# Edge tail mix product rebuilt from high and low parts, with earlier prefetches, a lighter receiver split and a rebalanced node loop

A Trainium2 kernel in raw Bass, reviewed for correctness before it was run.

## The reference

~~~python
import numpy as np
import jax
import jax.numpy as jnp
def _softmax(x, axis=-1):
    return jax.nn.softmax(x, axis=axis)
def _gelu(x):
    return jax.nn.gelu(x, approximate=True)
def _silu(x):
    return jax.nn.silu(x)
def _sigmoid(x):
    return jax.nn.sigmoid(x)
def _layernorm(x, axis=-1, eps=1e-05):
    m = jnp.mean(x, axis=axis, keepdims=True)
    v = jnp.var(x, axis=axis, keepdims=True)
    return (x - m) / jnp.sqrt(v + eps)
def _scatter_add(tgt, idx, src, axis=0):
    return tgt.at[idx].add(src)
def _segment_sum(src, seg, n):
    return jax.ops.segment_sum(src, seg, n)
kernel_name = 'mk_gnn_resnorm_d2_gnn_r64_eb349b'
def setup_inputs(seed: int=0):
    np.random.seed(seed)
    _w = jnp.asarray
    def _rec_inputs():
        import jax
        import jax.numpy as jnp
        _gk = jax.random.key(seed)
        x = -0.0003713 + 1 * jax.random.normal(jax.random.fold_in(_gk, 1), (50000, 256), jnp.float32)
        src = jax.random.randint(jax.random.fold_in(_gk, 2), (12500,), 0, 50000, jnp.int32)
        dst = jnp.minimum((50000 * jax.random.uniform(jax.random.fold_in(_gk, 3), (12500,)) ** 2.0).astype(jnp.int32), 49999)
        _o = jnp.argsort(dst, stable=True)
        src = src[_o]
        dst = dst[_o]
        edge_attr_64 = -8.4373e-05 + 1.00001 * jax.random.normal(jax.random.fold_in(_gk, 12), (12500, 64), jnp.float32)
        edge_weight = jax.random.uniform(jax.random.fold_in(_gk, 14), (12500,), jnp.float32, 0.0, 0.999998)
        node_type_100 = jax.random.randint(jax.random.fold_in(_gk, 15), (50000,), 0, 100, jnp.int32)
        return (x, src, dst, edge_attr_64, edge_weight, node_type_100)
    x, src, dst, edge_attr_64, edge_weight, node_type_100 = _rec_inputs()
    def _L0_gnn_setup():
        import jax, jax.numpy as jnp
        import numpy as np
        N = 50000
        M = 12500
        H = 8
        DK = 32
        DV = 32
        DE = 256
        INV_SQRT_DK = float(1.0 / np.sqrt(DK))
        key = jax.random.key(seed)
        k0, k1, k2, k3 = jax.random.split(key, 4)
        x = jax.random.normal(k0, (N, DE), dtype=jnp.float32)
        edge_index = jax.random.randint(k1, (2, M), 0, N, dtype=jnp.int64)
        qkv_out = (2 * DK + DV) * H
        W_qkv = jax.random.normal(k2, (qkv_out, DE), dtype=jnp.float32) / np.sqrt(DE).astype(np.float32)
        b_qkv = jnp.zeros((qkv_out,), dtype=jnp.float32)
        W_ff = jax.random.normal(k3, (DE, DV * H), dtype=jnp.float32) / np.sqrt(DV * H).astype(np.float32)
        b_ff = jnp.zeros((DE,), dtype=jnp.float32)
        return {'x': x, 'edge_index': edge_index, 'W_qkv': W_qkv, 'b_qkv': b_qkv, 'W_ff': W_ff, 'b_ff': b_ff}
    _L0_gnn_all = _L0_gnn_setup()
    _L0_gnn_in = {k: v for k, v in _L0_gnn_all.items() if k in ('W_qkv', 'b_qkv', 'W_ff', 'b_ff')}
    del _L0_gnn_all
    def _L1_gnn_setup():
        import jax, jax.numpy as jnp
        import numpy as np
        N = 50000
        E = 12500
        C = 256
        RBF = 64
        NUM_SPECIES = 100
        CUTOFF = 5.0
        key = jax.random.key(seed)
        ks = jax.random.split(key, 10)
        node_z = jax.random.randint(ks[0], (N,), 0, NUM_SPECIES)
        node_feats = jax.random.normal(ks[1], (N, C), dtype=jnp.float32)
        senders = jax.random.randint(ks[2], (E,), 0, N)
        receivers = jnp.sort(jax.random.randint(ks[3], (E,), 0, N))
        edge_weight = jax.random.uniform(ks[4], (E,), dtype=jnp.float32)
        edge_feats = jax.random.normal(ks[5], (E, RBF), dtype=jnp.float32)
        embed_table = jax.random.normal(ks[6], (NUM_SPECIES, C), dtype=jnp.float32)
        lim_dp = float(np.sqrt(6.0 / (RBF + C)))
        W_dist = jax.random.uniform(ks[7], (RBF, C), minval=-lim_dp, maxval=lim_dp, dtype=jnp.float32)
        b_dist = jnp.zeros((C,), dtype=jnp.float32)
        lim_cb = float(np.sqrt(6.0 / (2 * C + C)))
        W_comb = jax.random.uniform(ks[8], (2 * C, C), minval=-lim_cb, maxval=lim_cb, dtype=jnp.float32)
        b_comb = jnp.zeros((C,), dtype=jnp.float32)
        return {'node_z': node_z, 'node_feats': node_feats, 'senders': senders, 'receivers': receivers, 'edge_weight': edge_weight, 'edge_feats': edge_feats, 'embed_table': embed_table, 'W_dist': W_dist, 'b_dist': b_dist, 'W_comb': W_comb, 'b_comb': b_comb}
    _L1_gnn_all = _L1_gnn_setup()
    _L1_gnn_in = {k: v for k, v in _L1_gnn_all.items() if k in ('embed_table', 'W_dist', 'b_dist', 'W_comb', 'b_comb')}
    del _L1_gnn_all
    return {'x': x, 'src': src, 'dst': dst, 'edge_attr_64': edge_attr_64, 'edge_weight': edge_weight, 'node_type_100': node_type_100, 'L0_gnn_W_qkv': _L0_gnn_in['W_qkv'], 'L0_gnn_b_qkv': _L0_gnn_in['b_qkv'], 'L0_gnn_W_ff': _L0_gnn_in['W_ff'], 'L0_gnn_b_ff': _L0_gnn_in['b_ff'], 'L1_gnn_embed_table': _L1_gnn_in['embed_table'], 'L1_gnn_W_dist': _L1_gnn_in['W_dist'], 'L1_gnn_b_dist': _L1_gnn_in['b_dist'], 'L1_gnn_W_comb': _L1_gnn_in['W_comb'], 'L1_gnn_b_comb': _L1_gnn_in['b_comb']}
def reference(x, src, dst, edge_attr_64, edge_weight, node_type_100, L0_gnn_W_qkv, L0_gnn_b_qkv, L0_gnn_W_ff, L0_gnn_b_ff, L1_gnn_embed_table, L1_gnn_W_dist, L1_gnn_b_dist, L1_gnn_W_comb, L1_gnn_b_comb):
    import jax
    import jax.numpy as jnp
    def _L0_gnn_ref(x, edge_index, W_qkv, b_qkv, W_ff, b_ff):
        import jax, jax.numpy as jnp
        import numpy as np
        N = 50000
        M = 12500
        H = 8
        DK = 32
        DV = 32
        DE = 256
        INV_SQRT_DK = float(1.0 / np.sqrt(DK))
        senders, receivers = (edge_index[0], edge_index[1])
        qkv = x @ W_qkv.T + b_qkv
        Q = qkv[:, :DK * H].reshape(N, H, DK)
        K = qkv[:, DK * H:2 * DK * H].reshape(N, H, DK)
        V = qkv[:, 2 * DK * H:].reshape(N, H, DV)
        att = jnp.einsum('mhd,mhd->mh', Q[receivers], K[senders]) * INV_SQRT_DK
        seg_max = jax.ops.segment_max(att, receivers, num_segments=N)
        e = jnp.exp(att - jax.lax.stop_gradient(seg_max)[receivers])
        denom = jax.ops.segment_sum(e, receivers, num_segments=N)[receivers]
        attention = jnp.where(denom > 0, e / denom, jnp.zeros_like(e))
        out = jax.ops.segment_sum(attention[:, :, None] * V[senders], receivers, num_segments=N)
        return out.reshape(N, H * DV) @ W_ff.T + b_ff
    def _L1_gnn_ref(node_z, node_feats, senders, receivers, edge_weight, edge_feats, embed_table, W_dist, b_dist, W_comb, b_comb):
        import jax, jax.numpy as jnp
        import numpy as np
        N = 50000
        E = 12500
        C = 256
        RBF = 64
        NUM_SPECIES = 100
        CUTOFF = 5.0
        cut = 0.5 * (jnp.cos(edge_weight * jnp.pi / CUTOFF) + 1.0)
        cut = cut * (edge_weight < CUTOFF).astype(jnp.float32)
        W = (edge_feats @ W_dist + b_dist) * cut[:, None]
        x_j = embed_table[node_z][senders]
        msgs = x_j * W
        agg = jax.ops.segment_sum(msgs, receivers, num_segments=node_feats.shape[0])
        out = jnp.concatenate([node_feats, agg], axis=1) @ W_comb + b_comb
        return out
    edge_index = jnp.stack([src, dst])
    x = _layernorm(x + _L0_gnn_ref(x, edge_index, L0_gnn_W_qkv, L0_gnn_b_qkv, L0_gnn_W_ff, L0_gnn_b_ff), axis=-1)
    x = _layernorm(x + _L1_gnn_ref(node_type_100, x, src, dst, edge_weight, edge_attr_64, L1_gnn_embed_table, L1_gnn_W_dist, L1_gnn_b_dist, L1_gnn_W_comb, L1_gnn_b_comb), axis=-1)
    return x
_drawn_inputs = setup_inputs
def setup_inputs(seed=0):
    import zlib
    import numpy as np
    out = dict(_drawn_inputs(seed))
    spreads = {'L0_gnn_b_qkv': (0.0, 0.296),
     'L0_gnn_b_ff': (0.0, 0.1),
     'L1_gnn_b_dist': (0.0, 0.324),
     'L1_gnn_b_comb': (0.0, 0.1)}
    factors = {'edge_weight': 8.0}
    for name, (base, spread) in spreads.items():
        noise = np.random.default_rng([zlib.crc32(name.encode()), seed]).standard_normal(out[name].shape)
        drawn = base * np.exp(spread * noise) if base else spread * noise
        out[name] = jnp.asarray(drawn.astype(out[name].dtype))
    for name, factor in factors.items():
        out[name] = (out[name] * factor).astype(out[name].dtype)
    return out
~~~

## The kernel before

This version passed the check below.

Parts that the change does not touch are left out, as marked.

~~~python
from contextlib import ExitStack
import concourse.bass as bass
from concourse import mybir
import numpy as np
P = 128
ALU = mybir.AluOpType
ACT = mybir.ActivationFunctionType
AX = mybir.AxisListType
F32 = mybir.dt.float32
BF16 = mybir.dt.bfloat16
I32 = mybir.dt.int32
F32R = mybir.dt.float32r
EPS = 1e-5
FAR = 1.0e30
SKIP = float(1 << 20)
CUTOFF = 5.0
def after(eng, sem, count):
    if count > 0:
        eng.wait_ge(sem, count)
def build(nc, x, src, dst, attr, weight, ntype, w_qkv, b_qkv, w_ff, b_ff, table, w_dist, b_dist, w_comb, b_comb, out):
    N, D = x.shape
    E, RBF = attr.shape
    SPECIES = table.shape[0]
    DC = D // P
    HD = 32
    HPC = P // HD
    SCALE = float(1.0 / np.sqrt(HD))
    ROWS = 4
    STEP = P * ROWS
    SLOTS = 4
    G = -(-N // STEP)
    REST = N - (G - 1) * STEP
    REST_J = 3
    REST_P = REST // REST_J
    assert REST_P * REST_J == REST and REST_P % 16 == 0 and REST_P <= P and G % 2 == 0
    EB = 2 * P
    B = -(-E // EB)
    T = 2 * B
    FULL_T, REST_E = divmod(E, P)
    TL = 7
    NCH = T // TL
    CH = TL * P
    H8 = D // HD
    RC = NCH * H8
    assert NCH * TL == T and RC <= P
    CHUNKS = 10
    CHUNK = E // CHUNKS
    assert CHUNK * CHUNKS == E
    assert T == FULL_T + 1 and B % 2 == 1 and T <= P
    LEAD = 9
    AFTER = LEAD + B
    ctx = ExitStack()
    def sb(name, shape, dt=F32):
        return ctx.enter_context(nc.sbuf_tensor(name, shape, dt))
    def sem(name):
        return ctx.enter_context(nc.semaphore(name))
    def sems(name):
        return [sem(f"{name}{i}") for i in range(2)]
    ps = ctx.enter_context(nc.psum_tensor("ps", [P, 8, 512], F32))
# ... lines 60 to 78 left out
    w_raw = raw.enter_context(nc.sbuf_tensor("w_raw", [P, 3 * DC + DC, D], F32))
# ... lines 80 to 105 left out
    zT = whole.enter_context(nc.sbuf_tensor("zT", [P, 2, DC, ROWS * P], F32))
# ... lines 107 to 132 left out
    def so(name, shape, dt=F32):
        return sorting.enter_context(nc.sbuf_tensor(name, shape, dt))
# ... lines 135 to 147 left out
    def sx(name, shape, dt=F32):
        return softmax.enter_context(nc.sbuf_tensor(name, shape, dt))
# ... lines 150 to 153 left out
    def lp(name, shape, dt=F32):
        return last_pass.enter_context(nc.sbuf_tensor(name, shape, dt))
# ... lines 156 to 158 left out
    emb, msg = (lp(n, [P, 2, EB]) for n in ("emb", "msg"))
    ev, num, zeT = (lp(n, [P, 2, 2, EB]) for n in ("ev", "num", "zeT"))
    agg = lp("agg", [P, 3, 2, EB])
    est = lp("est", [P, 2, 6])
    emv = lp("emv", [P, 2, 2])
    esd1, er1, ess, esd2, er2 = (lp(n, [P, 2]) for n in ("esd1", "er1", "ess", "esd2", "er2"))
    t2 = lp("t2", [P, 2, D])
    ye, oe = (lp(n, [P, 2, 2, D]) for n in ("ye", "oe"))
    ejunk = lp("ejunk", [P, 2, D])
    last_pass.close()
    xs, xd = (sb(n, [P, 2, 2, D]) for n in ("xs", "xd"))
    xs_hi, xs_lo, xd_hi, xd_lo = (sb(n, [P, 2, EB], F32R) for n in ("xs_hi", "xs_lo", "xd_hi", "xd_lo"))
    xdT, vT = (sb(n, [P, 2, 2, EB]) for n in ("xdT", "vT"))
    qr, kr = (sb(n, [P, 2, EB]) for n in ("qr", "kr"))
    prod = sb("prod", [P, 2 * D])
    rest = sb("rest", [P, 13 * D])
    s_w = sem("weights_landed")
    s_rows = sem("edge_rows_landed")
    s_pad = sem("pads_set")
    s_const = sem("constants_set")
    s_lane = sem("lane_ready")
    s_id = sem("ident_ready")
    s_wchain = sem("weight_arithmetic")
    s_cm = sem("column_mean_ready")
    s_wready = sem("mix_weights_ready")
# ... lines 184 to 268 left out
    STEPS = ("flag0", "flag1", "flags", "running_maximum", "chunk_maximum", "flag_rows", "link0", "link1", "link2", "links", "far_links",
# ... lines 270 to 285 left out
    e_atc = sem("attributes_scaled")
    e_atp = sem("attributes_transposed")
    e_atT = sem("attributes_copied")
    e_hot = sem("onehot_ready")
    e_embp = sem("embedding_product")
    e_emb = sem("embedding_copied")
    e_wdp = sem("filter_product")
    e_msg = sem("messages_ready")
    e_agg = sem("aggregate_ready")
    e_ffp = sem("ff_product")
    e_z = sem("edge_z_ready")
    e_zp = sem("edge_z_transposed")
    e_st = sem("edge_stats")
    e_mv = sem("edge_moments")
    e_s1 = sem("edge_std1")
    e_r1 = sem("edge_rstd1")
    e_mixp = sem("mix_product")
    e_aggp = sem("aggregate_product")
    e_t2 = sem("aggregate_term_copied")
    e_y = sem("edge_y_ready")
    e_ss = sem("edge_squares_summed")
    e_s2 = sem("edge_std2")
    e_r2 = sem("edge_rstd2")
    e_oe = sem("edge_output_ready")
    src_o = nc.dram_tensor("src_o", [E], I32).ap()
    dst_o = nc.dram_tensor("dst_o", [E], I32).ap()
    weight_o = nc.dram_tensor("weight_o", [E], F32).ap()
    attr_o = nc.dram_tensor("attr_o", [E, RBF], F32).ap()
    type_rows = nc.dram_tensor("type_rows", [T * P], F32).ap()
    xd_o = nc.dram_tensor("xd_o", [B, P, 2 * EB], F32).ap()
    v_o = nc.dram_tensor("v_o", [B, P, 2 * EB], F32).ap()
    a_o = nc.dram_tensor("a_o", [H8, T * P], F32).ap()
    same_o = nc.dram_tensor("same_o", [T * P], F32).ap()
# ... lines 319 to 322 left out
    o_rest = out[(G - 1) * STEP:N, :].rearrange("(p j) d -> p (j d)", j=REST_J)
    attr_blocks = attr_o[0:(B - 1) * EB, :].rearrange("(b t p) r -> b p t r", t=2, p=P)
    ntype_rows = ntype.rearrange("(n a) -> n a", a=1)
    def inside(g):
        return 0 <= g < G
    def size(g):
        return (REST_P, REST_J) if g == G - 1 else (P, ROWS)
    def half(g, j):
        return 2 + (2 * g + j // 2) % 3
    def relaxed(g):
        return g >= AFTER
    def split(g):
        return 2 if relaxed(g + 1) else 3
    def within(b):
        return 0 <= b < B
    def in_parts(g):
        return within(g - LEAD)
    def lows(g):
        return DC * min(max(g - LEAD, 0), B)
    def flat(a):
        return a.rearrange("p c n -> p (c n)")
    def own(eng, passed):
        eng.sem_inc(passed, 1)
    A, AB, C = 5, slice(5, 7), 7
    @block.sync
    def _(sp):
# ... lines 349 to 396 left out
        def attributes():
            with sp.If(sp.value_load(unsorted[0:1, 0:1], min_val=0, max_val=E) < 2):
                sp.dma_start(attr_o, attr).then_inc(o_attr, 16)
        def row(a, lo, hi):
            return a[lo:hi].rearrange("(a n) -> a n", a=1)
        def chunk_load(t):
# ... lines 403 to 410 left out
        def keep_values(b):
            par = b % 2
            sp.wait_ge(e_v, 2 * (b + 1))
            sp.dma_start(v_o[b], flat(vT[:, par])).then_inc(e_vo[par], 16)
        def keep_receivers(b):
            par = b % 2
            sp.wait_ge(e_xdc, b + 1)
            sp.dma_start(xd_o[b], flat(xdT[:, par])).then_inc(e_xdo[par], 16)
        def same_store(t):
            sp.wait_ge(c_mask, 1)
            sp.dma_start(row(same_o, CH * t, CH * (t + 1)), same_c[H8 * t:H8 * t + 1, :]).then_inc(c_same, 16)
        type_blocks = type_rows.rearrange("(b n) -> b n", n=EB)
        def type_load(n):
            par = n % 2
            after(sp, e_hot, n - 1)
            sp.dma_start(tybc[:, par, :], type_blocks[n:n + 1, :].to_broadcast([P, EB])).then_inc(e_tb[par], 16)
        def attribute_load(n):
            par = n % 2
            after(sp, e_atc, 3 * (n - 1))
# ... lines 430 to 434 left out
        def value_load(n):
            par = n % 2
            after(sp, e_ev, n - 1)
            sp.dma_start(flat(v2[:, par]), v_o[n]).then_inc(l_ev[par], 16)
        def attention_load(n):
            par = n % 2
            after(sp, e_ev, n - 1)
            for q in range(HPC):
                sp.dma_start(abc[q * HD:(q + 1) * HD, par],
                             a_o[q:H8:HPC, EB * n:EB * (n + 1)].rearrange("(a c) n -> a c n", a=1).to_broadcast([HD, DC, EB])).then_inc(l_ev[par], 16)
        def same_load(n):
            par = n % 2
            after(sp, e_agg, 2 * (n - 1))
            sp.dma_start(sbc[:, par, :], row(same_o, EB * n, EB * (n + 1)).to_broadcast([P, EB])).then_inc(l_s[par], 16)
        def receiver_load(n):
            par = n % 2
            after(sp, e_z, 2 * (n - 1))
            sp.dma_start(flat(xd2[:, par]), xd_o[n]).then_inc(l_x[par], 16)
        sp.wait_ge(o_done, 1)
        sp.wait_ge(o_copied, 16 * 3)
        for g in range(G):
# ... lines 456 to 474 left out
                    same_store(t + (g - AFTER - 2) * (NCH // 2))
            if g == AFTER + 27:
                sp.wait_ge(c_step, step["attention"])
                sp.dma_start(a_o.rearrange("h (t j) -> t h j", t=NCH), a_c[:]).then_inc(c_out, 16)
            if g == AFTER + 28:
                for par in range(2):
                    n = len(range(par, B, 2))
                    sp.wait_ge(e_xdo[par], 16 * n)
                    sp.wait_ge(e_vo[par], 16 * n)
                sp.wait_ge(c_same, 16 * NCH)
                sp.wait_ge(o_attr, 16)
            if g == AFTER + 29 or g == AFTER + 30:
                sp.wait_ge(c_out, 16)
                value_load(g - AFTER - 29)
                attention_load(g - AFTER - 29)
            if g == AFTER + 31 or g == AFTER + 32:
                n = g - AFTER - 31
                same_load(n)
                receiver_load(n)
                attribute_load(n)
            if g == AFTER + 34:
                sp.wait_ge(s_tyc, 1)
                sp.dma_start(type_rows.rearrange("(t p) -> t p", p=P), ty_rows[:]).then_inc(s_tys, 16)
            if g == AFTER + 36:
                sp.wait_ge(s_tys, 16)
                type_load(0)
                type_load(1)
        for g in range(G - 3, G):
            store(g)
        for i in range(-1, B):
            if 2 <= i + 3 < B:
                type_load(i + 3)
                attribute_load(i + 3)
            if 2 <= i + 2 < B:
                value_load(i + 2)
                attention_load(i + 2)
            if 2 <= i + 1 < B:
                same_load(i + 1)
            if 2 <= i < B:
                receiver_load(i)
# ... lines 515 to 517 left out
    def _(pool):
# ... lines 519 to 531 left out
        def move(t, e0):
            own(pool, s_pool_passed)
            for to, a in ((m_rank, rank_i), (m_src, s_src), (m_dst, s_dst), (m_wgt, s_wgt)):
                pool.tensor_copy(to[:], a[:, t:t + 1] if isinstance(t, int) else a[:, bass.ds(t, 1)]).then_inc(q_col, 1)
            pool.dma_start(m_attr[:], attr[e0:e0 + P, :] if isinstance(t, int) else attr[bass.ds(e0, P), :]).then_inc(q_attr, 16)
            pool.wait_ge(q_col, 4 * (t + 1))
            own(pool, s_pool_passed)
            pool.wait_ge(q_attr, 16 * (t + 1))
            own(pool, s_pool_passed)
            for to, a in ((src_o.rearrange("(n a) -> n a", a=1), m_src), (dst_o.rearrange("(n a) -> n a", a=1), m_dst),
                          (weight_o.rearrange("(n a) -> n a", a=1), m_wgt), (attr_o, m_attr)):
                pool.indirect_dma_start(to, bass.IndirectOffsetOnAxis(m_rank[:], 0), a[:], None,
                                        bounds_check=E - 1, oob_is_err=False).then_inc(q_out, 16)
            pool.wait_ge(q_out, 64 * (t + 1))
        pool.wait_ge(o_flag, 1)
# ... lines 547 to 567 left out
        def z_add(g):
# ... lines 569 to 575 left out
            pool.tensor_tensor(z, xx, bb, ALU.add).then_inc(n_z, 1)
        def final(g):
            q = g % SLOTS
            np_, nj = size(g)
# ... lines 580 to 589 left out
            after(pool, e_xdp, n - 1)
            for t in range(2):
                pool.indirect_dma_start(xd[:, par, t, :], None, x, bass.IndirectOffsetOnAxis(idx[:, n, 2 + t:3 + t], 0)).then_inc(e_g[par], 16)
            after(pool, e_xsp, n - 1)
            for t in range(2):
                pool.indirect_dma_start(xs[:, par, t, :], None, x, bass.IndirectOffsetOnAxis(idx[:, n, t:t + 1], 0)).then_inc(e_g[par], 16)
        def weigh(n):
            par = n % 2
            pool.wait_ge(l_ev[par], 80 * (n // 2 + 1))
            after(pool, e_num, 2 * (n - 1))
            after(pool, e_z, 2 * (n - 1))
            pool.tensor_tensor(ev[:, par], abc[:, par], v2[:, par], ALU.mult).then_inc(e_ev, 1)
        def scatter(n):
            par = n % 2
            pool.wait_ge(e_oe, 2 * (n + 1))
            for t in range(2):
                pool.indirect_dma_start(out, bass.IndirectOffsetOnAxis(idx[:, n, 4 + t:5 + t], 0), oe[:, par, t, :], None,
                                        bounds_check=N - 1, oob_is_err=False).then_inc(e_sc[par], 16)
        pool.iota(lane_i[:], [[0, 1]], base=0, channel_multiplier=1).then_inc(s_lane, 1)
        pool.wait_ge(s_w1, 16 * 4)
        for g in range(3):
            z_add(g)
        for g in range(G):
            if g == LEAD - 3:
                pool.wait_ge(s_idx, 1)
# ... lines 615 to 629 left out
                pool.tensor_scalar(neg_a[:], same_c[:], FAR, -FAR, ALU.mult, ALU.add).then_inc(c_neg, 1)
            if g == AFTER + 2:
                pool.wait_ge(c_mask, 2)
                pool.tensor_scalar(neg_b[:], next_c[:], FAR, -FAR, ALU.mult, ALU.add).then_inc(c_neg, 1)
            if g == AFTER + 5:
                pool.wait_ge(c_mask, 3)
                pool.wait_ge(c_step, step["running_maximum"])
                pool.tensor_scalar(neg_a[:], first_c[:], FAR, -FAR, ALU.mult, ALU.add).then_inc(c_neg, 1)
            if g == AFTER + 6:
                pool.wait_ge(c_mask, 4)
                pool.wait_ge(c_step, step["chunk_maximum"])
                pool.tensor_scalar(neg_b[:], last_c[:], FAR, -FAR, ALU.mult, ALU.add).then_inc(c_neg, 1)
            if g == AFTER + 33:
                pool.wait_ge(n_ty, 16 * T)
                pool.tensor_copy(tyf[:], ty[:, :, 0]).then_inc(n_tf, 1)
        final(G - 2)
        final(G - 1)
        pool.wait_ge(c_step, step["attention"])
        pool.wait_ge(c_out, 16)
        pool.wait_ge(c_same, 16 * NCH)
        for i in range(-1, B + 4):
            if i == 4:
                for q in range(SLOTS):
                    pool.wait_ge(n_out[q], 16 * len(range(q, G, SLOTS)))
            if within(i - 4):
                scatter(i - 4)
            if within(i + 1):
                weigh(i + 1)
        for par in range(2):
            pool.wait_ge(e_sc[par], 32 * len(range(par, B, 2)))
    @block.tensor
    def _(pe):
        mm = pe.matmul
        pe.wait_ge(s_id, 1)
        pe.wait_ge(s_wchain, 7)
        for k in range(DC):
            last = mm(ps[:, 3, 0:D], ones_mean[:], wc[:, k, :], start=k == 0, stop=k == DC - 1)
        last.then_inc(s_cm, 1)
        def x_transposes(g):
            q = g % SLOTS
            np_, nj = size(g)
# ... lines 671 to 710 left out
        def columns(n):
# ... lines 712 to 722 left out
            last.then_inc(e_xsp, 1)
        def edge_product(to, hi, lo, o):
            for t in range(2):
                e = t * P
# ... lines 727 to 732 left out
        def q_product(b):
            pe.wait_ge(e_xdh, b + 1)
            pe.wait_ge(e_xdl, b + 1)
            after(pe, e_q, b)
            edge_product(bank(C), xd_hi, xd_lo, 0).then_inc(e_qp, 1)
        def k_product(b):
            pe.wait_ge(e_xsh, b + 1)
            pe.wait_ge(e_xsl, b + 1)
            pe.wait_ge(e_xdc, b + 1)
            edge_product(bank(A), xs_hi, xs_lo, D).then_inc(e_kp, 1)
        def v_product(b):
            to = bank(A + 1)
# ... lines 745 to 768 left out
        def carry_columns(n):
            pe.wait_ge(c_step, step["sum_carries" if n else "maximum_carries"])
            for k in range(2):
                last = mm(ps[0:RC, C, 3 * P + k:3 * P + k + 1], cr[0:1, k, :], one_col[0:1, :], start=True, stop=True)
# ... lines 773 to 777 left out
        FF, ZP, MIX, AGG, AT, EMB, WD = (0, 1), 2, 3, 4, 5, 6, 7
# ... lines 779 to 786 left out
        def z_rows(n):
            par = n % 2
            pe.wait_ge(e_z, 2 * (n + 1))
            after(pe, e_st, n)
            for t in range(2):
                for c in range(DC):
                    last = pe.transpose(bank(ZP)[:, t, c * P:(c + 1) * P], zeT[:, par, c, t * P:(t + 1) * P], ident[:])
            last.then_inc(e_zp, 1)
        def rows_product(to, cols_of, weights, bias):
            for t in range(2):
                if bias:
                    mm(to[:, t, :], ones_r[:], b_rows[:, 2, :], start=True, stop=False)
                for k in range(DC):
                    last = mm(to[:, t, :], cols_of[:, k, t * P:(t + 1) * P], weights[:, k, :], start=k == 0 and not bias, stop=k == DC - 1)
            return last
        def mix(n):
            after(pe, e_y, 2 * n)
            rows_product(bank(MIX), zeT[:, n % 2], w_mix, False).then_inc(e_mixp, 1)
        def aggregate(n):
            pe.wait_ge(e_agg, 2 * (n + 1))
            after(pe, e_t2, n)
            rows_product(bank(AGG), agg[:, n % 3], wc[:, DC:2 * DC, :], True).then_inc(e_aggp, 1)
        def attribute_columns(n):
            pe.wait_ge(e_atc, 3 * (n + 1))
            after(pe, e_atT, n)
            for t in range(2):
                last = pe.transpose(ps[0:RBF + 1, AT, t * P:(t + 1) * P], atc[:, t, :], ident[:])
            last.then_inc(e_atp, 1)
        def embedding(n):
            pe.wait_ge(e_hot, n + 1)
# ... lines 817 to 830 left out
        pe.wait_ge(s_hs, 5)
        mm(ps[0:1, 4, 0:1], descents[:], one_col[0:T, :], start=True, stop=True).then_inc(o_sum, 1)
        pe.wait_ge(s_wready, 2)
        pe.wait_ge(o_flag, 1)
        for g in range(G):
# ... lines 836 to 867 left out
            z_product(g, 1)
        pe.wait_ge(c_out, 16)
        pe.wait_ge(c_same, 16 * NCH)
        pe.wait_ge(s_tyc, 1)
# ... lines 872 to 891 left out
    def _(act):
# ... lines 893 to 898 left out
        def std1(g):
# ... lines 900 to 903 left out
            act.activation(sd1[0:np_, q, 0:nj], mv[0:np_, q, 0:nj, 1], ACT.Sqrt, bias=eps_col[0:np_, :]).then_inc(n_s1, 1)
        def squares(g, h):
            q = g % SLOTS
            np_, nj = size(g)
# ... lines 908 to 912 left out
            last.then_inc(n_ss, 1)
        def std2(g):
            q = g % SLOTS
            np_, nj = size(g)
            act.wait_ge(n_ss, 2 * (g + 1))
            after(act, n_r2, g - SLOTS + 1)
            act.activation(sd2[0:np_, q, 0:nj], ss[0:np_, q, 0:nj], ACT.Sqrt, bias=eps_col[0:np_, :]).then_inc(n_s2, 1)
        def final(g):
            q = g % SLOTS
            np_, nj = size(g)
# ... lines 923 to 928 left out
        def weight_copies(k):
            act.wait_ge(s_wtp, 8 * k + 4)
            act.activation(w_hi[:, k, 0:2 * D], ps[:, A, :], ACT.Copy).then_inc(s_wtc, 1)
            act.wait_ge(s_wtp, 8 * k + 8)
            act.activation(w_hi[:, k, 2 * D:3 * D], ps[:, A + 1, 0:D], ACT.Copy).then_inc(s_wtc, 1)
            act.activation(wff[:, k, :], ps[:, A + 1, D:2 * D], ACT.Copy).then_inc(s_wtc, 1)
        def parts(n):
            par = n % 2
            act.wait_ge(e_xdp, n + 1)
            after(act, e_qp, n)
            act.activation(flat(xd_hi), ps[:, A, :], ACT.Copy).then_inc(e_xdh, 1)
            after(act, e_xdo[par], 16 * (n // 2))
            act.activation(flat(xdT[:, par]), ps[:, A, :], ACT.Copy).then_inc(e_xdc, 1)
            act.wait_ge(e_xsp, n + 1)
            after(act, e_vp, n)
            act.activation(flat(xs_hi), ps[:, A + 1, :], ACT.Copy).then_inc(e_xsh, 1)
        def q_copy(b):
            act.wait_ge(e_qp, b + 1)
            after(act, e_prod, b)
            act.activation(flat(qr), ps[:, C, :], ACT.Copy).then_inc(e_q, 1)
        def v_copy(b):
            par = b % 2
            act.wait_ge(e_vp, b + 1)
            after(act, e_vo[par], 16 * (b // 2))
            for c in range(2):
                act.activation(vT[:, par, c, :], bank(A + 1)[:, c, :], ACT.Identity, bias=bqkv[:, 4 + c:5 + c]).then_inc(e_v, 1)
        def scaled(n):
            par = n % 2
            act.wait_ge(e_at[par], 16 * (n // 2 + (2 if n == B - 1 else 1)))
            after(act, e_atp, n)
            for t in range(2):
                act.activation(atc[:, t, 0:RBF], at[:, par, t, :], ACT.Copy, scale=cut[:, n, t:t + 1]).then_inc(e_atc, 1)
            act.activation(atc[:, :, RBF], cut[:, n, 0:2], ACT.Copy).then_inc(e_atc, 1)
        def attribute_copy(n):
            act.wait_ge(e_atp, n + 1)
            after(act, e_wdp, n)
            act.activation(atT[:], ps[0:RBF + 1, 5, 0:EB], ACT.Copy).then_inc(e_atT, 1)
        def embedding_copy(n):
            act.wait_ge(e_embp, n + 1)
            after(act, e_msg, n)
            act.activation(flat(emb), ps[:, 6, :], ACT.Copy).then_inc(e_emb, 1)
        def edge_std1(n):
            act.wait_ge(e_mv, 2 * (n + 1))
            after(act, e_r1, n)
            act.activation(esd1[:], emv[:, :, 1], ACT.Sqrt, bias=eps_col[:]).then_inc(e_s1, 1)
        def agg_term(n):
            act.wait_ge(e_aggp, n + 1)
            after(act, e_y, 2 * n)
            act.activation(flat(t2), ps[:, 4, :], ACT.Copy).then_inc(e_t2, 1)
        def edge_squares(n):
            par = n % 2
            act.wait_ge(e_y, 2 * (n + 1))
            after(act, e_s2, n)
            for t in range(2):
                last = act.activation(ejunk[:, t, :], ye[:, par, t, :], ACT.Square, scale=float(D ** -0.5), accum_out=ess[:, t:t + 1])
            last.then_inc(e_ss, 1)
            act.wait_ge(e_ss, n + 1)
            after(act, e_r2, n)
            act.activation(esd2[:], ess[:], ACT.Sqrt, bias=eps_col[:]).then_inc(e_s2, 1)
        def edge_final(n):
# ... lines 989 to 991 left out
            for t in range(2):
                act.activation(oe[:, par, t, :], ye[:, par, t, :], ACT.Copy, scale=er2[:, t:t + 1]).then_inc(e_oe, 1)
        act.wait_ge(s_w1, 16 * 4)
        zT_copy(0)
        std1(0)
        for g in range(G):
            b = g - LEAD
            if inside(g + 1):
                std1(g + 1)
            if within(b):
                parts(b)
            if inside(g - 1):
                squares(g - 1, 0)
            if relaxed(g):
                final(g - 2)
                if inside(g + 1):
                    zT_copy(g + 1)
                squares(g - 1, 1)
                std2(g - 1)
            else:
                if inside(g - 1):
                    squares(g - 1, 1)
                    std2(g - 1)
                if inside(g + 1):
                    zT_copy(g + 1)
                if inside(g - 2):
                    final(g - 2)
            if g == 5:
                act.wait_ge(s_echain, 7)
                act.activation(ct[:, 3, :], ct[:, 2, :], ACT.Sin, bias=half_pi[:], scale=-float(np.pi) / CUTOFF).then_inc(s_sin, 1)
            if g == 6 or g == 7:
                weight_copies(g - 6)
            if g == 3:
                act.wait_ge(s_wready, 2)
                for k in range(DC):
                    act.activation(mix_hi[:, k, :], w_mix[:, k, :], ACT.Copy).then_inc(s_mix, 1)
            if within(b):
                q_copy(b)
                v_copy(b)
# ... lines 1031 to 1033 left out
            if g == AFTER + 33:
                act.wait_ge(s_tyt, 1)
                act.activation(ty_rows[:], ps[0:T, A, 0:P], ACT.Copy).then_inc(s_tyc, 1)
        squares(G - 1, 0)
        final(G - 2)
        squares(G - 1, 1)
        std2(G - 1)
        final(G - 1)
        act.wait_ge(c_out, 16)
        act.wait_ge(c_same, 16 * NCH)
        scaled(0)
        for i in range(-1, B + 3):
            if within(i + 1):
                attribute_copy(i + 1)
            if within(i + 2):
                scaled(i + 2)
            if within(i - 3):
                edge_final(i - 3)
            if within(i - 2):
                edge_std1(i - 2)
                agg_term(i - 2)
            if within(i + 1):
                embedding_copy(i + 1)
            if within(i - 2):
                edge_squares(i - 2)
    @block.vector
    def _(dve):
        dve.memset(half_pi[:], float(np.pi) / 2).then_inc(s_hs, 1)
        dve.memset(eps_col[:], EPS).then_inc(s_hs, 1)
        dve.memset(one_col[:], 1.0).then_inc(s_hs, 1)
        dve.memset(b_rows[:].bitcast(F32), 0.0).then_inc(s_hs, 1)
# ... lines 1065 to 1077 left out
        for c in range(2 * DC):
            dve.tensor_scalar(wc[:, c, :], wc[:, c, :], wc_mean[:, c:c + 1], None, ALU.subtract).then_inc(s_wchain, 1)
        dve.tensor_scalar(bc[:], bc[:], bc_mean[:], None, ALU.subtract).then_inc(s_wchain, 1)
        dve.wait_ge(s_wchain, 7)
        dve.wait_ge(o_rows, 16 * 4)
# ... lines 1083 to 1086 left out
        for c in range(DC):
            dve.tensor_tensor(w_mix[:, c, :], wc[:, c, :], ps[:, 3, 0:D], ALU.subtract).then_inc(s_wready, 1)
        dve.wait_ge(o_sum, 1)
        dve.tensor_copy(unsorted[:], ps[0:1, 4, 0:1]).then_inc(o_flag, 1)
# ... lines 1091 to 1196 left out
        def rstd2(g):
# ... lines 1198 to 1201 left out
            after(dve, n_oa, g - SLOTS + 1)
            dve.reciprocal(r2[0:np_, q, 0:nj], sd2[0:np_, q, 0:nj]).then_inc(n_r2, 1)
        def final(g):
            q = g % SLOTS
            np_, nj = size(g)
            dve.wait_ge(n_r2, g + 1)
            after(dve, n_out[q], 16 * (g // SLOTS))
            for j in range(split(g), nj):
                last = dve.tensor_scalar(on[0:np_, q, j * D:(j + 1) * D], yn[0:np_, q, j * D:(j + 1) * D],
                                         r2[0:np_, q, j:j + 1], None, ALU.mult, ALU.add, accum_out=row_sum[0:np_, q, j:j + 1])
            last.then_inc(n_od, 1)
        def receiver_low(n):
            dve.wait_ge(e_xdc, n + 1)
            dve.wait_ge(e_xdh, n + 1)
            after(dve, e_qp, n)
            dve.tensor_tensor(xd_lo[:], xdT[:, n % 2], xd_hi[:], ALU.subtract).then_inc(e_xdl, 1)
        def source_low(n):
            dve.wait_ge(e_xsh, n + 1)
            after(dve, e_vp, n)
            dve.tensor_tensor(xs_lo[:], bank(A + 1), xs_hi[:], ALU.subtract).then_inc(e_xsl, 1)
        def z_low(g):
            for c in range(DC):
                dve.wait_ge(n_tc, 2 * g + c + 1)
                after(dve, n_y, 2 * (g - 1))
                dve.scalar_tensor_tensor(out=z_lo[:, g % 2, c, :], in0=ps[:, c, :], scalar=bff_col[:, c:c + 1], in1=z_hi[:, g % 2, c, :],
                                         op0=ALU.add, op1=ALU.subtract).then_inc(n_zl, 1)
        by_chunk = att[:].rearrange("p (g r h) -> p r g h", g=TL, h=H8)
        def scores(b):
            dve.wait_ge(e_kp, b + 1)
            dve.wait_ge(e_q, b + 1)
            dve.tensor_tensor(prod[:], ps[:, A, :], flat(qr), ALU.mult).then_inc(e_prod, 1)
            dve.wait_ge(e_prod, b + 1)
            heads = prod[:].rearrange("p (t h f) -> p t h f", t=2, f=HD)
# ... lines 1235 to 1240 left out
        def weight_low(k):
            dve.wait_ge(s_wtc, 3 * (k + 1))
            dve.tensor_tensor(w_lo[:, k, 0:2 * D], ps[:, A, :], w_hi[:, k, 0:2 * D], ALU.subtract).then_inc(s_wlo, 1)
            dve.tensor_tensor(w_lo[:, k, 2 * D:3 * D], ps[:, A + 1, 0:D], w_hi[:, k, 2 * D:3 * D], ALU.subtract).then_inc(s_wlo, 1)
        def bias_parts():
            dve.wait_ge(s_w, 16 * 7)
# ... lines 1247 to 1250 left out
            dve.wait_ge(s_blow, 2)
            dve.tensor_tensor(b_rows[HD:HD + 1], b_raw[HD:HD + 1], b_hi[HD:HD + 1], ALU.subtract).then_inc(s_brow, 1)
        def table_parts():
            dve.wait_ge(s_w, 16 * 7)
            dve.tensor_copy(tab2[:, 0, :], tab[:]).then_inc(s_tab, 1)
            dve.wait_ge(s_tab, 1)
            dve.tensor_tensor(tab2[:, 1, :], tab[:], tab2[:, 0, :], ALU.subtract).then_inc(s_tab, 1)
        scores_c = ps[0:RC, AB, :].rearrange("p a n -> p (a n)")[:, 0:CH]
        def in_rows(n, k):
# ... lines 1260 to 1265 left out
        def carries(n, link, first, op):
            dve.tensor_tensor_scan(out=lr[0:1, 0, 1:RC + 1], data0=link[0:1, 2, :], data1=row4[0:1, 0, :], initial=first, op0=op[0], op1=op[1]).then_inc(c_step, 1)
            dve.tensor_tensor_scan(out=lr[0:1, 1, 1:RC + 1][:, ::-1], data0=link[0:1, 3, ::-1], data1=row4[0:1, 1, ::-1], initial=first, op0=op[0], op1=op[1]).then_inc(c_step, 1)
            dve.wait_ge(c_step, step["sum_scans" if n else "maximum_scans"])
            for k in range(2):
                dve.tensor_tensor(cr[0:1, k, :].rearrange("p (t h) -> p h t", h=H8), lr[0:1, k, 2 * k:2 * k + RC].rearrange("p (h t) -> p h t", h=H8),
                                  link[0:1, k, :].rearrange("p (h t) -> p h t", h=H8), op[0]).then_inc(c_step, 1)
        def carry_in(n):
            dve.wait_ge(c_colp, n + 1)
            dve.tensor_copy(carry[:, n, :], ps[0:RC, C, 3 * P:3 * P + 2]).then_inc(c_step, 1)
            dve.wait_ge(c_step, step["sum_columns" if n else "maximum_columns"])
        def softmax_step(k):
            if k == -2:
# ... lines 1279 to 1322 left out
            elif k == 12:
                dve.wait_ge(c_step, step["maximum"])
                dve.tensor_tensor(run_c[:], scores_c, a_c[:], ALU.subtract).then_inc(c_step, 1)
            elif k == 14:
                dve.wait_ge(c_ex, 1)
# ... lines 1328 to 1349 left out
        def sums(n):
            par = n % 2
            dve.wait_ge(l_s[par], 16 * (n // 2 + 1))
            dve.wait_ge(e_ev, n + 1)
            after(dve, e_num, 2 * n)
            after(dve, e_ffp, n - 1)
            for c in range(2):
                dve.tensor_tensor_scan(out=num[:, par, c, :], data0=sbc[:, par, :], data1=ev[:, par, c, :],
                                       initial=num[:, 1 - par, c, EB - 1:EB] if n else 0.0, op0=ALU.mult, op1=ALU.add).then_inc(e_num, 1)
        def edge_z(n):
            par = n % 2
            dve.wait_ge(e_ffp, n + 1)
            dve.wait_ge(l_x[par], 16 * (n // 2 + 1))
            after(dve, e_zp, n - 1)
            after(dve, e_mixp, n - 1)
            for c in range(2):
                dve.scalar_tensor_tensor(out=zeT[:, par, c, :], in0=bank(par)[:, c, :], scalar=bff_col[:, c:c + 1], in1=xd2[:, par, c, :],
                                         op0=ALU.add, op1=ALU.add).then_inc(e_z, 1)
        def messages(n):
            par = n % 2
            now, past = n % 3, (n - 1) % 3
            dve.wait_ge(e_wdp, n + 1)
            dve.wait_ge(e_emb, n + 1)
            after(dve, e_agg, 2 * n)
            dve.tensor_tensor(msg[:], bank(7), emb[:], ALU.mult).then_inc(e_msg, 1)
            dve.wait_ge(e_msg, n + 1)
            after(dve, e_aggp, n - 2)
            for c in range(2):
                dve.tensor_tensor_scan(out=agg[:, now, c, :], data0=sbc[:, par, :], data1=msg[:, c, :],
                                       initial=agg[:, past, c, EB - 1:EB] if n else 0.0, op0=ALU.mult, op1=ALU.add).then_inc(e_agg, 1)
        def onehot(n):
            par = n % 2
# ... lines 1382 to 1394 left out
        def edge_y(n):
# ... lines 1396 to 1399 left out
            dve.wait_ge(e_r1, n + 1)
            dve.wait_ge(e_mixp, n + 1)
            dve.wait_ge(e_t2, n + 1)
            after(dve, e_oe, 2 * (n - 1))
            for t in range(2):
                dve.scalar_tensor_tensor(out=ye[:, par, t, :], in0=bank(3)[:, t, :], scalar=er1[:, t:t + 1], in1=t2[:, t, :],
                                         op0=ALU.mult, op1=ALU.add).then_inc(e_y, 1)
        def edge_rstd2(n):
            dve.wait_ge(e_s2, n + 1)
            after(dve, e_oe, 2 * n)
            dve.reciprocal(er2[:], esd2[:]).then_inc(e_r2, 1)
        for g in range(2):
            stats(g)
            moments(g)
        rstd1(0)
        for g in range(G):
            b = g - LEAD
            if relaxed(g - 1):
                rstd2(g - 2)
            if inside(g - 1):
                y(g - 1, 1)
            if inside(g + 2):
                stats(g + 2)
            if within(b):
                receiver_low(b)
            y(g, 0)
            if within(b):
                source_low(b)
            if inside(g + 2):
                moments(g + 2)
            if inside(g + 1):
                rstd1(g + 1)
            if inside(g - 1) and not relaxed(g):
# ... lines 1433 to 1449 left out
            if g == 4:
                dve.wait_ge(s_mix, 2)
                for k in range(DC):
                    dve.tensor_tensor(mix_lo[:, k, :], w_mix[:, k, :], mix_hi[:, k, :], ALU.subtract).then_inc(s_mix, 1)
            if g == LEAD + 30:
                table_parts()
# ... lines 1456 to 1458 left out
        rstd2(G - 1)
        dve.wait_ge(c_out, 16)
        dve.wait_ge(c_same, 16 * NCH)
        for i in range(-2, B + 3):
# ... lines 1463 to 1475 left out
_INS = ["x", "src", "dst", "edge_attr_64", "edge_weight", "node_type_100", "L0_gnn_W_qkv", "L0_gnn_b_qkv", "L0_gnn_W_ff",
        "L0_gnn_b_ff", "L1_gnn_embed_table", "L1_gnn_W_dist", "L1_gnn_b_dist", "L1_gnn_W_comb", "L1_gnn_b_comb"]
def kernel(**inputs):
# ... lines 1479 to 1484 left out
    for name in _INS:
        a = _np.ascontiguousarray(inputs[name])
        arrays[f"in_{name}_dram"] = a
        args.append(nc.dram_tensor(f"in_{name}_dram", a.shape, _mybir.dt.from_np(a.dtype), kind="ExternalInput").ap())
    out = nc.dram_tensor("out_dram", inputs["x"].shape, _mybir.dt.float32, kind="ExternalOutput").ap()
# ... lines 1490 to 1493 left out
~~~

## The change

The edge tail's mix product stops using full fp32 operands. ScalarE rounds `zeT` into `ze_hi`, GpSimd forms `ze_lo`, and TensorE adds three F32R products against `mix_hi` and `mix_lo`, with the parts kept in the idle `z_lo` buffer. Value, same-flag, receiver and attribute prefetches no longer wait for the attention store. The receiver low part is taken straight from PSUM so VectorE need not wait for the `xdT` copy, and the relaxed node steps move work from ScalarE to GpSimd.

~~~diff
--- before.py
+++ after.py
@@ -167,8 +167,9 @@
     ejunk = lp("ejunk", [P, 2, D])
     last_pass.close()
     xs, xd = (sb(n, [P, 2, 2, D]) for n in ("xs", "xd"))
     xs_hi, xs_lo, xd_hi, xd_lo = (sb(n, [P, 2, EB], F32R) for n in ("xs_hi", "xs_lo", "xd_hi", "xd_lo"))
+    ze_hi, ze_lo = (z_lo[:, 0, c, :].rearrange("p (c n) -> p c n", c=2) for c in range(DC))
     xdT, vT = (sb(n, [P, 2, 2, EB]) for n in ("xdT", "vT"))
     qr, kr = (sb(n, [P, 2, EB]) for n in ("qr", "kr"))
     prod = sb("prod", [P, 2 * D])
     rest = sb("rest", [P, 13 * D])
@@ -294,8 +295,10 @@
     e_agg = sem("aggregate_ready")
     e_ffp = sem("ff_product")
     e_z = sem("edge_z_ready")
     e_zp = sem("edge_z_transposed")
+    e_zh = sem("edge_z_high_parts")
+    e_zl = sem("edge_z_low_parts")
     e_st = sem("edge_stats")
     e_mv = sem("edge_moments")
     e_s1 = sem("edge_std1")
     e_r1 = sem("edge_rstd1")
@@ -331,9 +334,9 @@
         return 2 + (2 * g + j // 2) % 3
     def relaxed(g):
         return g >= AFTER
     def split(g):
-        return 2 if relaxed(g + 1) else 3
+        return 1 if relaxed(g + 1) else 3
     def within(b):
         return 0 <= b < B
     def in_parts(g):
         return within(g - LEAD)
@@ -483,23 +486,23 @@
                     sp.wait_ge(e_vo[par], 16 * n)
                 sp.wait_ge(c_same, 16 * NCH)
                 sp.wait_ge(o_attr, 16)
             if g == AFTER + 29 or g == AFTER + 30:
-                sp.wait_ge(c_out, 16)
                 value_load(g - AFTER - 29)
-                attention_load(g - AFTER - 29)
+                same_load(g - AFTER - 29)
             if g == AFTER + 31 or g == AFTER + 32:
-                n = g - AFTER - 31
-                same_load(n)
-                receiver_load(n)
-                attribute_load(n)
+                receiver_load(g - AFTER - 31)
+                attribute_load(g - AFTER - 31)
             if g == AFTER + 34:
                 sp.wait_ge(s_tyc, 1)
                 sp.dma_start(type_rows.rearrange("(t p) -> t p", p=P), ty_rows[:]).then_inc(s_tys, 16)
             if g == AFTER + 36:
                 sp.wait_ge(s_tys, 16)
                 type_load(0)
                 type_load(1)
+            if g == AFTER + 37 or g == AFTER + 38:
+                sp.wait_ge(c_out, 16)
+                attention_load(g - AFTER - 37)
         for g in range(G - 3, G):
             store(g)
         for i in range(-1, B):
             if 2 <= i + 3 < B:
@@ -598,8 +601,13 @@
             pool.wait_ge(l_ev[par], 80 * (n // 2 + 1))
             after(pool, e_num, 2 * (n - 1))
             after(pool, e_z, 2 * (n - 1))
             pool.tensor_tensor(ev[:, par], abc[:, par], v2[:, par], ALU.mult).then_inc(e_ev, 1)
+        def edge_z_low(n):
+            pool.wait_ge(e_z, 2 * (n + 1))
+            pool.wait_ge(e_zh, n + 1)
+            after(pool, e_mixp, n)
+            pool.tensor_tensor(flat(ze_lo), flat(zeT[:, n % 2]), flat(ze_hi), ALU.subtract).then_inc(e_zl, 1)
         def scatter(n):
             par = n % 2
             pool.wait_ge(e_oe, 2 * (n + 1))
             for t in range(2):
@@ -638,9 +646,9 @@
             if g == AFTER + 6:
                 pool.wait_ge(c_mask, 4)
                 pool.wait_ge(c_step, step["chunk_maximum"])
                 pool.tensor_scalar(neg_b[:], last_c[:], FAR, -FAR, ALU.mult, ALU.add).then_inc(c_neg, 1)
-            if g == AFTER + 33:
+            if g == AFTER + 26:
                 pool.wait_ge(n_ty, 16 * T)
                 pool.tensor_copy(tyf[:], ty[:, :, 0]).then_inc(n_tf, 1)
         final(G - 2)
         final(G - 1)
@@ -654,8 +662,10 @@
             if within(i - 4):
                 scatter(i - 4)
             if within(i + 1):
                 weigh(i + 1)
+            if within(i - 1):
+                edge_z_low(i - 1)
         for par in range(2):
             pool.wait_ge(e_sc[par], 32 * len(range(par, B, 2)))
     @block.tensor
     def _(pe):
@@ -800,9 +810,17 @@
                     last = mm(to[:, t, :], cols_of[:, k, t * P:(t + 1) * P], weights[:, k, :], start=k == 0 and not bias, stop=k == DC - 1)
             return last
         def mix(n):
             after(pe, e_y, 2 * n)
-            rows_product(bank(MIX), zeT[:, n % 2], w_mix, False).then_inc(e_mixp, 1)
+            pe.wait_ge(e_zh, n + 1)
+            pe.wait_ge(e_zl, n + 1)
+            for t in range(2):
+                for k in range(DC):
+                    hi, lo = (a[:, k, t * P:(t + 1) * P] for a in (ze_hi, ze_lo))
+                    mm(bank(MIX)[:, t, :], hi, mix_hi[:, k, :], start=k == 0, stop=False)
+                    mm(bank(MIX)[:, t, :], hi, mix_lo[:, k, :], start=False, stop=False)
+                    last = mm(bank(MIX)[:, t, :], lo, mix_hi[:, k, :], start=False, stop=k == DC - 1)
+            last.then_inc(e_mixp, 1)
         def aggregate(n):
             pe.wait_ge(e_agg, 2 * (n + 1))
             after(pe, e_t2, n)
             rows_product(bank(AGG), agg[:, n % 3], wc[:, DC:2 * DC, :], True).then_inc(e_aggp, 1)
@@ -970,8 +988,12 @@
         def edge_std1(n):
             act.wait_ge(e_mv, 2 * (n + 1))
             after(act, e_r1, n)
             act.activation(esd1[:], emv[:, :, 1], ACT.Sqrt, bias=eps_col[:]).then_inc(e_s1, 1)
+        def edge_z_high(n):
+            act.wait_ge(e_z, 2 * (n + 1))
+            after(act, e_mixp, n)
+            act.activation(flat(ze_hi), flat(zeT[:, n % 2]), ACT.Copy).then_inc(e_zh, 1)
         def agg_term(n):
             act.wait_ge(e_aggp, n + 1)
             after(act, e_y, 2 * n)
             act.activation(flat(t2), ps[:, 4, :], ACT.Copy).then_inc(e_t2, 1)
@@ -1001,22 +1023,17 @@
             if within(b):
                 parts(b)
             if inside(g - 1):
                 squares(g - 1, 0)
-            if relaxed(g):
-                final(g - 2)
-                if inside(g + 1):
-                    zT_copy(g + 1)
+            if relaxed(g) and inside(g + 1):
+                zT_copy(g + 1)
+            if inside(g - 1):
                 squares(g - 1, 1)
                 std2(g - 1)
-            else:
-                if inside(g - 1):
-                    squares(g - 1, 1)
-                    std2(g - 1)
-                if inside(g + 1):
-                    zT_copy(g + 1)
-                if inside(g - 2):
-                    final(g - 2)
+            if not relaxed(g):
+                zT_copy(g + 1)
+            if inside(g - 2):
+                final(g - 2)
             if g == 5:
                 act.wait_ge(s_echain, 7)
                 act.activation(ct[:, 3, :], ct[:, 2, :], ACT.Sin, bias=half_pi[:], scale=-float(np.pi) / CUTOFF).then_inc(s_sin, 1)
             if g == 6 or g == 7:
@@ -1048,8 +1065,10 @@
             if within(i + 2):
                 scaled(i + 2)
             if within(i - 3):
                 edge_final(i - 3)
+            if within(i - 1):
+                edge_z_high(i - 1)
             if within(i - 2):
                 edge_std1(i - 2)
                 agg_term(i - 2)
             if within(i + 1):
@@ -1210,12 +1229,11 @@
                 last = dve.tensor_scalar(on[0:np_, q, j * D:(j + 1) * D], yn[0:np_, q, j * D:(j + 1) * D],
                                          r2[0:np_, q, j:j + 1], None, ALU.mult, ALU.add, accum_out=row_sum[0:np_, q, j:j + 1])
             last.then_inc(n_od, 1)
         def receiver_low(n):
-            dve.wait_ge(e_xdc, n + 1)
             dve.wait_ge(e_xdh, n + 1)
             after(dve, e_qp, n)
-            dve.tensor_tensor(xd_lo[:], xdT[:, n % 2], xd_hi[:], ALU.subtract).then_inc(e_xdl, 1)
+            dve.tensor_tensor(xd_lo[:], bank(A), xd_hi[:], ALU.subtract).then_inc(e_xdl, 1)
         def source_low(n):
             dve.wait_ge(e_xsh, n + 1)
             after(dve, e_vp, n)
             dve.tensor_tensor(xs_lo[:], bank(A + 1), xs_hi[:], ALU.subtract).then_inc(e_xsl, 1)
@@ -1360,9 +1378,10 @@
             par = n % 2
             dve.wait_ge(e_ffp, n + 1)
             dve.wait_ge(l_x[par], 16 * (n // 2 + 1))
             after(dve, e_zp, n - 1)
-            after(dve, e_mixp, n - 1)
+            after(dve, e_zh, n - 1)
+            after(dve, e_zl, n - 1)
             for c in range(2):
                 dve.scalar_tensor_tensor(out=zeT[:, par, c, :], in0=bank(par)[:, c, :], scalar=bff_col[:, c:c + 1], in1=xd2[:, par, c, :],
                                          op0=ALU.add, op1=ALU.add).then_inc(e_z, 1)
         def messages(n):
@@ -1413,12 +1432,12 @@
             moments(g)
         rstd1(0)
         for g in range(G):
             b = g - LEAD
+            if inside(g - 1):
+                y(g - 1, 1)
             if relaxed(g - 1):
                 rstd2(g - 2)
-            if inside(g - 1):
-                y(g - 1, 1)
             if inside(g + 2):
                 stats(g + 2)
             if within(b):
                 receiver_low(b)
~~~

## The check

The check is the build for the chip, then a run in the instruction-level simulator with its race detector on. The run must end, and the outputs must be finite and agree with the reference within bounds. The ways it can end:

A. it passes
B. a data race: two accesses to the same memory (SBUF, PSUM or DRAM) that nothing orders, a PSUM bank conflict among them
C. a semaphore race: a wait that different increments can meet, or an increment or clear that is not ordered with a wait and can change what the wait sees
D. deadlock or hang: instructions wait on each other for ever, whether the build finds the cycle, the simulator stops, or the run times out
E. NaN or inf turns up in an output or on the way
F. wrong values: finite, but they differ from the reference by more than the check allows
G. a read of memory that was never written or still holds another tile's data, or an access out of bounds
H. the build refuses the kernel: no space, an operand or instruction that the hardware rules do not allow, or a check of the builder such as low-precision accumulation
I. the chip stops the program with an error

## The review, before the run

**Receiver split, bank A (least trusted).** `parts(n)` on ScalarE reads bank 5 twice. `flat(xd_hi), ps[:, A, :]` increments `e_xdh`, then `flat(xdT[:, par]), ps[:, A, :]` increments `e_xdc`.

VectorE used to wait for both and read `xdT` from SBUF. Now `receiver_low` waits only for `e_xdh` and reads `bank(A)`. Nothing orders that read against ScalarE's second read of the same bank on all 128 partitions. `after(act, e_xdo[par], 16 * (n // 2))` concerns a DMA two blocks back, so it does not separate them. At 512 columns each, the two reads both follow the `xd_hi` copy in each of 49 trips.

There is no write hazard. `k_product` waits for `e_xdc`, and for `e_xsl`, which VectorE issues after `receiver_low`. But the Trainium skill's PSUM page counts ScalarE-read with VectorE-read on one bank and quadrant as a collision. Elsewhere in the visible code the second reader waits: `source_low` for the only ScalarE read of its bank, `weight_low` for all three copies, `z_low` per bank. If the detector works by bank and counts reads, this is reported first. If it flags only pairs containing a write, it is silent.

**Mix operands.** `ze_hi` is rewritten after `e_mixp >= n`. `mix(n-1)` waited for `e_zl >= n`, so GpSimd's read is covered too. `ze_lo` has the same wait. `edge_z(n)` reuses `zeT[par]` after `e_zp`, `e_zh` and `e_zl` reach n-1, which covers all three readers of block n-2. These counts hold.

**`z_lo` reuse.** Its node use ends at `g < AFTER`. The first write of `ze_hi` follows `e_z`, which follows `e_ffp`, which follows the node products in TensorE order. Each 512-column slice gives [128, 2, 256], matching `zeT`.

**Accumulation.** Each t has one `start` (k = 0, first product) and one `stop` (k = 1, last product). The second t clears bits only after the first t is complete. The dropped lo·lo term is small, and `mix_hi`/`mix_lo` already exist as split operands.

**Tail order.** `edge_z_low(n)` sits in GpSimd trip n+1, after `scatter(n-3)` and `weigh(n+2)`. Those need `edge_final(n-3)`, `sums(n)`, `edge_z(n)` and the loads for n+2. None of these needs `mix(n)`.

ScalarE's `edge_z_high(n)` follows `attribute_copy(n+2)`, so TensorE must issue those attribute columns before `mix(n)`. VectorE must reach `edge_z(n)` before `edge_y(n-1)`. Both loop bodies are hidden, so some risk of a cycle remains.

**Early loads.** By AFTER+28 SP has waited for `step["attention"]`, `c_same`, `e_xdo` and `e_vo`. Of the softmax data only `a_c`, still being stored, could be live. `v2`, `sbc`, `xd2`, `at` and `tybc` must therefore not overlay `a_c`, and the hidden offsets decide that. `attention_load` keeps `c_out`. The trigger steps are 95 and 96, inside G = 98. `l_ev` still receives 16 + 64 = 80 per block.

**Type copy.** GpSimd now waits for `n_ty` at 16·98 at AFTER+26. All 98 gathers must be issued before that step; their schedule is not shown.

**Node loop.** `split` = 1 leaves GpSimd j = 1..3, or 1..2 in the last step. ScalarE still runs `final(g-2)` once per step and follows with G-2 and G-1. `rstd2(g-2)` needs `std2(g-2)` from ScalarE's previous step, and nothing that `y(g-1, 1)` waits for depends on `rstd2(g-2)`, so moving `y(g-1, 1)` ahead closes no cycle. The rest of the `final` bodies is hidden.

**Build and values.** Two more semaphores are added. F32R output from GpSimd is new in the visible code. The PSUM value subtracted in `receiver_low` equals what `xdT` held, so the numbers should not move.

Chances: A 0.36, B 0.47, C 0.02, D 0.07, E 0.01, F 0.02, G 0.01, H 0.03, I 0.01.

Forecast: B

## The result

The version failed with a data race.

~~~text
PsumBankConflict: PSUM bank conflict (core 0): DVE READ(ps) and the earlier Activation READ(ps) both use PSUM bank 5, partitions 0-31, and nothing orders them: the earlier instruction is Activation instruction #103 and engine DVE is only synchronized with Activation instructions through #102. Two engines may not access one 2048-byte PSUM bank within the same 32-partition quadrant at the same time, reads included and whether or not their bytes overlap (here partitions 0-127 on Activation and 0-127 on DVE): the bank is one single-ported RAM per partition and the hardware does not arbitrate. On trn2 the NEFF runs to completion and NRT reports TRAINIUM_NC_ERROR_TYPE_PSUM_COLLISION (NRT_EXEC_COMPLETED_WITH_ERR, code 1004), a colliding read can return corrupted data and a colliding Activation or DVE write is mostly dropped; measured for every pairing of a PE write, an Activation read or write and a DVE read or write in one block, clean across quadrants and across banks. Order the two with a semaphore wait, or put them on different banks. (neuron-cc's scheduler fences such pairs, in a pass concourse does not run; Tile serializes the accesses to each PSUM bank.)
Prior Instruction I-12739 : ACT Activation out=[dt.float32@xdT_set:[[1024, 128], [1, 512]]] in=[dt.float32@ps_set+2560:[[4096, 128], [1, 512]], 0, 1, 0] func=ActivationFunctionType.Copy  update:S[receiver_rows_copied]++1
Current Instruction I-17606 : DVE TensorTensor wait:S[receiver_high_parts]>=1 out=[dt.float32r@xd_lo_set:[[512, 128], [1, 512]]] in=[dt.float32@ps_set+2560:[[4096, 128], [1, 512]], dt.float32r@xd_hi_set:[[512, 128], [1, 512]]] op=AluOpType.subtract  update:S[receiver_low_parts]++1
~~~

## The repair

A later version passed the same check. Against the failing version:

~~~diff
--- before.py
+++ after.py
@@ -1224,18 +1224,19 @@
             q = g % SLOTS
             np_, nj = size(g)
             dve.wait_ge(n_r2, g + 1)
             after(dve, n_out[q], 16 * (g // SLOTS))
             for j in range(split(g), nj):
                 last = dve.tensor_scalar(on[0:np_, q, j * D:(j + 1) * D], yn[0:np_, q, j * D:(j + 1) * D],
                                          r2[0:np_, q, j:j + 1], None, ALU.mult, ALU.add, accum_out=row_sum[0:np_, q, j:j + 1])
             last.then_inc(n_od, 1)
         def receiver_low(n):
+            dve.wait_ge(e_xdc, n + 1)
             dve.wait_ge(e_xdh, n + 1)
             after(dve, e_qp, n)
             dve.tensor_tensor(xd_lo[:], bank(A), xd_hi[:], ALU.subtract).then_inc(e_xdl, 1)
         def source_low(n):
             dve.wait_ge(e_xsh, n + 1)
             after(dve, e_vp, n)
             dve.tensor_tensor(xs_lo[:], bank(A + 1), xs_hi[:], ALU.subtract).then_inc(e_xsl, 1)
         def z_low(g):
             for c in range(DC):
~~~

## Why

**The fault.** In `parts(n)` ScalarE reads PSUM bank 5 (`A`) twice in a row:

`act.activation(flat(xd_hi), ps[:, A, :], ACT.Copy).then_inc(e_xdh, 1)`

`act.activation(flat(xdT[:, par]), ps[:, A, :], ACT.Copy).then_inc(e_xdc, 1)`

Before the change, `receiver_low` waited for both semaphores and took its first operand from `xdT` in SBUF. `receiver_low` then did not touch bank 5 at all. The `e_xdc` wait was needed so that `xdT` was written before it was read.

The change made two edits in that function. It moved the operand to `bank(A)`, and it dropped `dve.wait_ge(e_xdc, n + 1)`. The data dependency on `xdT` did go away. But the new operand puts VectorE on the bank that the `xdT` copy reads, so that wait, or another ordering of the two reads, became necessary for a different reason.

**How the message arises.** The prior instruction writes `xdT_set`, reads `ps_set+2560` and increments `receiver_rows_copied`, which is `e_xdc`. Offset 2560 is 5 × 512 fp32 elements, so this is bank 5.

The current instruction reads the same offset, writes `xd_lo_set`, and waits for `receiver_high_parts` (`e_xdh`) to be at least 1. That wait is `n + 1`, so n = 0. It is the first edge block, at g = LEAD = 9.

The tool says VectorE is synchronized with Activation instructions only through #102, while the `xdT` copy is #103. This fits the `xd_hi` copy, which stands directly before it, being #102. At n = 0, completion of the `xd_hi` copy is the only thing `receiver_low` waits for, and ScalarE is free to start the `xdT` copy at the same moment. Both accesses cover partitions 0-127, so every quadrant of the bank is shared.

The remaining wait, `after(dve, e_qp, n)`, is skipped at n = 0. For later n it counts TensorE products of earlier blocks. ScalarE's `after(act, e_xdo[par], 16 * (n // 2))` waits for an earlier DMA. Neither orders the two reads. By the code shown, the pair is unordered in all 49 blocks; the run stopped at the first.

**The repair.** One line returns: `dve.wait_ge(e_xdc, n + 1)`. The increment of `e_xdc` sits on the `xdT` copy itself, so VectorE's read of bank 5 starts only after ScalarE's second read has completed. This is a real ordering of the two accesses, not a way of quieting the check. The operand stays `bank(A)`, so the PSUM read was never wrong in itself.

Because `e_xdc` is incremented by the later of two instructions on the same ScalarE stream, VectorE again waits for the `xdT` copy. The shorter wait that the change aimed at in this function is gone. No timing is shown.

**Lines with nothing to do with it.** The repair touches nothing else, and the repaired version passed. So the following stand as written under this check: the high and low mix product in `z_lo`, the new `e_zh` and `e_zl` counts, the earlier loads, the earlier `n_ty` wait, `split` = 1 and the reordered node loop.

**Another way.** Keeping both waits and reading `xdT[:, n % 2]` again would restore this function as it stood in the version that passed before the change. In combination with the rest of the change it was not run.

**Not settled.** The evidence does not show how often the two reads would overlap in time, nor whether any value would have come out wrong.

## On a chip

Yes, wherever the two reads overlap in time: the Trainium skill's PSUM page reports that a ScalarE read and a VectorE read on one bank and quadrant raise a collision error, with the run ending in status 1004 and the readers mostly getting wrong data. Here that could corrupt `xd_lo`, `xdT` or both. How often they would overlap in this kernel is not run.

## The review in hindsight

The forecast was right. The deciding step was listing both ScalarE reads of bank 5 in `parts(n)` and asking which increment releases VectorE: "Nothing orders that read against ScalarE's second read of the same bank on all 128 partitions." It also ruled out the `e_xdo` wait as an accidental ordering and noted that there was no write hazard, which left the read-read pair that the tool named.

Two flaws are real. The review kept 0.36 on a pass because "If it flags only pairs containing a write, it is silent." The rule it had already cited counts reads against reads, and the check's description names a PSUM bank conflict among the races, so that doubt deserved less weight.

It also called `source_low` a case of "the only ScalarE read of its bank". `v_copy` reads `bank(A + 1)` as well, later, after `e_vp`. The comparison holds only for the reads in `parts`, and should have said so. Neither flaw changed the letter.

## What to carry to other kernels

When an operand moves from an SBUF copy to the PSUM bank it was copied from, list every other engine's access to that bank, reads included, and find the semaphore that orders each one. A wait that looks redundant because its data dependency has gone may still be needed to keep two engines off one bank. When an engine reads a bank several times, check that each of those reads is ordered before or after the second engine's access: a wait for the read whose result it uses does not order the later ones.
